# A change to a kernel

A Trainium2 kernel in Tile for eight cores. Each change is traced through the code before it is run; then its result is given, and at the end why.

## The inputs

From the reference program:

~~~python
kernel_name = 'mk_conv_preact_d2_conv_nchw384_e232f1'
def setup_float32(seed: int = 0):
    np.random.seed(seed)
    _w = jnp.asarray
    def _rec_inputs():
        import jax
        import jax.numpy as jnp
        _gk = jax.random.key(0)
        x = -0.0001538 + 1 * jax.random.normal(jax.random.fold_in(_gk, 1), (16, 384, 32, 32), jnp.float32)
        return x
    x = _rec_inputs()
    def _L0_conv_setup():
        import jax, jax.numpy as jnp
        import numpy as np
        B, C, H, W = (16, 384, 32, 32)
        NUM_HEADS = 8
        HEAD_DIM = C // NUM_HEADS
        SCALE = HEAD_DIM ** (-0.5)
        key = jax.random.key(0)
        k0, k1, k2, k3 = jax.random.split(key, 4)
        s = 0.02
        return {'x': jax.random.normal(k0, (B, C, H, W), dtype=jnp.float32), 'w_qkv': jax.random.normal(k1, (3 * C, C), dtype=jnp.float32) * s, 'w_proj': jax.random.normal(k2, (C, C), dtype=jnp.float32) * s, 'b_proj': jax.random.normal(k3, (C,), dtype=jnp.float32) * s}
    _L0_conv_all = _L0_conv_setup()
    _L0_conv_in = {k: v for k, v in _L0_conv_all.items() if k in ('w_qkv', 'w_proj', 'b_proj', )}
    del _L0_conv_all
    def _L1_conv_setup():
        import jax, jax.numpy as jnp
        import numpy as np
        STRIDE = 1
        PAD = 3
        def _dwconv(x, w, stride, pad):
            C = x.shape[1]
            return jax.lax.conv_general_dilated(x, w, window_strides=(stride, stride), padding=[(pad, pad), (pad, pad)], dimension_numbers=('NCHW', 'OIHW', 'NCHW'), feature_group_count=C)
        key = jax.random.key(0)
        k1, k2 = jax.random.split(key)
        x = jax.random.normal(k1, (16, 384, 64, 64), dtype=jnp.float32)
        k_sz = 7
        fan_out = 1 * k_sz * k_sz
        std = np.sqrt(2.0 / fan_out).astype(np.float32)
        weight = jax.random.normal(k2, (384, 1, k_sz, k_sz), dtype=jnp.float32) * std
        return {'x': x, 'weight': weight}
    _L1_conv_all = _L1_conv_setup()
    _L1_conv_in = {k: v for k, v in _L1_conv_all.items() if k in ('weight', )}
    del _L1_conv_all
    return {
        "x": x,
        "L0_conv_w_qkv": _L0_conv_in["w_qkv"],
        "L0_conv_w_proj": _L0_conv_in["w_proj"],
        "L0_conv_b_proj": _L0_conv_in["b_proj"],
        "L1_conv_weight": _L1_conv_in["weight"],
    }
def setup_inputs():
    return {k: jnp.asarray(v).astype(jnp.bfloat16) for k, v in setup_float32(0).items()}
~~~

## The kernel

This version passes the check below.

~~~python
import concourse.bass as bass
import concourse.tile as tile
from concourse import mybir
from concourse.masks import make_identity
from concourse.replica_groups import get_cc_xor_peer_info
BF = mybir.dt.bfloat16
I32 = mybir.dt.int32
F32 = mybir.dt.float32
ALU = mybir.AluOpType
AF = mybir.ActivationFunctionType
AX = mybir.AxisListType
POOL = mybir.EngineType.Pool
SP = mybir.EngineType.SP
PSUM = bass.MemoryType.PSUM
DRAM = bass.MemoryType.DRAM
C, N, D, NH = 384, 1024, 48, 8
G = [list(range(8))]
SCALE = D ** -0.5
EPS = 1e-5
LO, HI = 1e-30, 1e30
HP = 4000
NOSYNC = mybir.DependencyInfo(mybir.DependencyClass.NoSync, mybir.DependencyReason.DATA)
PEE, ACTE, DVEE = mybir.EngineType.PE, mybir.EngineType.Activation, mybir.EngineType.DVE
def input_shard_spec():
    return {
        "x": (("core_a", "core_b", "hbm"), None, None, None),
        "L1_conv_weight": (("core_a", "core_b", "hbm"), None, None, None),
    }
def bc(ap, shape):
    return ap.broadcast_to(shape)
def kernel(tc, ins, outs):
    nc = tc.nc
    V, S, T, P = nc.vector, nc.scalar, nc.tensor, nc.gpsimd
    x, wqkv, wproj = ins["x"], ins["L0_conv_w_qkv"], ins["L0_conv_w_proj"]
    bproj, wconv = ins["L0_conv_b_proj"], ins["L1_conv_weight"]
    out = outs[0]
    from contextlib import ExitStack
    with ExitStack() as es:
        cst = es.enter_context(tc.tile_pool(name="cst", bufs=1))
        wk = es.enter_context(tc.tile_pool(name="wk", bufs=2))
        ps = es.enter_context(tc.tile_pool(name="ps", bufs=2, space=PSUM))
        dr = es.enter_context(tc.tile_pool(name="dr", bufs=1, space=DRAM))
        S.preload_act_table_set("natural_log_exp_and_others")
        xr = []
        for i in range(2):
            t = cst.tile([128, 3, N], BF, name=f"xr{i}")
            xr.append(t)
        xv = [x[i].rearrange("(t p) h w -> p t (h w)", p=128) for i in range(2)]
        for t in range(3):
            nc.sync.dma_start(out=xr[0][:, t], in_=xv[0][:, t])
        wraw = wk.tile([128, 9, C], BF, tag="gt", name="wraw")
        nc.scalar.dma_start(out=wraw[:], in_=wqkv[:, :].rearrange("(t p) c -> p t c", p=128))
        wpraw = wk.tile([128, 3, C], BF, tag="send", bufs=1, name="wpraw")
        nc.scalar.dma_start(out=wpraw[:], in_=wproj[:, :].rearrange("(t p) c -> p t c", p=128))
        nc.sync.dma_start(out=xr[1][:], in_=xv[1])
        biasb = cst.tile([128, C], BF, name="biasb")
        nc.scalar.dma_start(out=biasb[:], in_=bproj[:].partition_broadcast(128))
        cw = cst.tile([48, 49], BF, name="cw")
        nc.scalar.dma_start(out=cw[:], in_=wconv[:, :, :, :].rearrange("c o h w -> c (o h w)"))
        ident = cst.tile([128, 128], BF, name="ident")
        make_identity(nc, ident[:])
        ones1 = cst.tile([128, 1], BF, name="ones1")
        V.memset(ones1[:], 1.0)
        Gm = cst.tile([128, 3, C], F32, name="Gm")
        P.memset(Gm[:], 1.0)
        for t in range(3):
            g3 = Gm[:, t].rearrange("p (g j) -> p g j", j=12)
            P.affine_select(out=g3, in_=g3, pattern=[[-12, 32], [0, 12]], compare_op=ALU.is_ge,
                            fill=0.0, base=128 * t, channel_multiplier=1)
            P.affine_select(out=g3, in_=g3, pattern=[[12, 32], [0, 12]], compare_op=ALU.is_ge,
                            fill=0.0, base=11 - 128 * t, channel_multiplier=-1)
        S4 = cst.tile([48, 4], F32, name="S4")
        P.memset(S4[:], 1.0 / (12 * N))
        P.affine_select(out=S4[:], in_=S4[:], pattern=[[-12, 4]], compare_op=ALU.is_ge,
                        fill=0.0, base=0, channel_multiplier=1)
        P.affine_select(out=S4[:], in_=S4[:], pattern=[[12, 4]], compare_op=ALU.is_ge,
                        fill=0.0, base=11, channel_multiplier=-1)
        ones48 = cst.tile([48, 128], F32, name="ones48")
        V.memset(ones48[:], 1.0)
        onesf = cst.tile([128, 1], F32, name="onesf")
        V.memset(onesf[:], 1.0)
        mhalf = cst.tile([128, 1], F32, name="mhalf")
        V.memset(mhalf[:], -0.5)
        bank = ps.tile([128, 512], F32, tag="bank", bufs=1, name="bank")
        T.matmul(bank[:, 0:128], ident[:], ident[:], start=True, stop=True, skip_group_check=True)
        WqT = cst.tile([128, 3, 4, 128], BF, name="WqT")
        WkT = cst.tile([128, 3, 4, 128], BF, name="WkT")
        WvT = cst.tile([128, 3, C], BF, name="WvT")
        WpT = cst.tile([128, 3, C], BF, name="WpT")
        V.memset(WqT[:], 0.0)
        V.memset(WkT[:], 0.0)
        def wtr(q3):
            for k in range(3):
                pt = ps.tile([128, 3, 128], BF, tag="mm", name="pt")
                for j in range(3):
                    src = wraw[:, q3 * 3 + j] if q3 < 3 else wpraw[:, j]
                    T.transpose(pt[:, j], src[:, 128 * k:128 * k + 128], ident[:])
                flat = pt[:].rearrange("p a b -> p (a b)")
                if q3 < 2:
                    dst = (WqT, WkT)[q3][:, k].rearrange("p a (h z) -> p (a h) z", z=64)[:, :, 0:48]
                    S.copy(dst, flat.rearrange("p (h d) -> p h d", d=48))
                else:
                    S.copy((WvT if q3 == 2 else WpT)[:, k], flat)
        xh = []
        def gn1(i):
            st = wk.tile([128, 3, 2, 6], F32, tag="bnst", name="st")
            mv = wk.tile([128, 3, 2], F32, tag="bnmv", name="mv")
            for t in range(3):
                for h in range(2):
                    V.bn_stats(st[:, t, h], xr[i][:, t, 512 * h:512 * h + 512])
                V.bn_aggr(mv[:, t], st[:, t])
            e2 = wk.tile([128, 3, 2], F32, tag="bne2", name="e2")
            V.tensor_tensor(e2[:, :, 1], mv[:, :, 0], mv[:, :, 0], ALU.mult)
            V.tensor_tensor(e2[:, :, 1], e2[:, :, 1], mv[:, :, 1], ALU.add)
            V.tensor_copy(e2[:, :, 0], mv[:, :, 0])
            pg = ps.tile([128, 3, 2], F32, tag="mm", name="pg")
            for t2 in range(3):
                srcs = [t for t in range(3) if abs(t - t2) <= 1]
                for n_, t in enumerate(srcs):
                    T.matmul(pg[:, t2], Gm[:, t, 128 * t2:128 * t2 + 128], e2[:, t],
                             start=(n_ == 0), stop=(n_ == len(srcs) - 1))
            gs = wk.tile([128, 3, 2], F32, tag="gs", name="gs")
            V.tensor_scalar(gs[:], pg[:], 1.0 / 12, None, ALU.mult)
            ab = wk.tile([128, 2, 3], F32, tag="ab", name="ab")
            V.tensor_tensor(ab[:, 0], gs[:, :, 0], gs[:, :, 0], ALU.mult)
            V.tensor_tensor(ab[:, 0], gs[:, :, 1], ab[:, 0], ALU.subtract)
            rsqrt(ab[:, 0], ab[:, 0], i == 1)
            V.tensor_tensor(ab[:, 1], gs[:, :, 0], ab[:, 0], ALU.mult)
            V.tensor_scalar(ab[:, 1], ab[:, 1], -1.0, None, ALU.mult)
            xt = wk.tile([128, 3, N], BF, tag="xh", bufs=1, name="xt")
            for t in range(3):
                if i == 0 and t == 1:
                    S.activation(xt[:, t], xr[i][:, t], AF.Identity, bias=ab[:, 1, t:t + 1], scale=ab[:, 0, t:t + 1])
                    continue
                V.tensor_scalar(xt[:, t], xr[i][:, t], ab[:, 0, t:t + 1], ab[:, 1, t:t + 1], ALU.mult, ALU.add)
            return xt
        def rsqrt(o, v, pool=False):
            V.tensor_scalar(o, v, 0.0, EPS, ALU.max, ALU.add)
            if pool:
                P.tensor_tensor(o, o, bc(mhalf[:], [128, o.shape[1]]), ALU.pow)
                return
            S.activation(o, o, AF.Ln)
            S.activation(o, o, AF.Exp, scale=-0.5)
        W49 = cst.tile([48, 4, 49], F32, name="W49")
        Wpad = wk.tile([48, 64, 15], BF, tag="pe", bufs=4, name="Wpad")
        V.memset(Wpad[:], 0.0)
        def rot(dst, src):
            d3 = W49[:, dst].rearrange("c (a b) -> c a b", b=7)
            s3 = src.rearrange("c (a b) -> c a b", b=7)
            for i in range(7):
                P.tensor_copy(d3[:, i, :], s3[:, :, 6 - i])
        Tz = cst.tile([128, 48, 12, 32], BF, name="Tz")
        def toeplitz():
            P.tensor_copy(W49[:, 0], cw[:])
            rot(1, W49[:, 0])
            P.tensor_tensor(W49[:, 0], W49[:, 0], W49[:, 1], ALU.add)
            rot(1, W49[:, 0])
            rot(2, W49[:, 1])
            P.tensor_tensor(W49[:, 0], W49[:, 0], W49[:, 2], ALU.add)
            P.tensor_scalar(Wpad[:, 28:35, 4:11].rearrange("c x y -> c y x"),
                            W49[:, 0].rearrange("c (y x) -> c y x", x=7), 0.25, 0.0, ALU.mult, ALU.add)
            wd = dr.tile([48, 64 * 15], BF, name="wd")
            nc.sync.dma_start(out=wd[:], in_=Wpad[:].rearrange("c x y -> c (x y)"))
            we = dr.tile([32, 48, 484], BF, name="we")
            wdap = wd[:]
            nc.sync.dma_start(out=we[:].rearrange("x c u -> c x u"),
                              in_=bass.AP(wdap.tensor, wdap.offset + 31 * 15, [[960, 48], [-15, 32], [1, 484]]))
            CH = 16
            for c0 in range(0, 48, CH):
                stg = wk.tile([128, CH, 480], BF, tag="gt", name="stg")
                for yi in range(4):
                    nc.sync.dma_start(out=stg[32 * yi:32 * yi + 32], in_=we[:, c0:c0 + CH, 3 - yi:483 - yi])
                for cc in range(CH):
                    P.tensor_copy(Tz[:, c0 + cc], stg[:, cc].rearrange("p (x u) -> p u x", u=15)[:, 0:12, :])
        qT = {}
        kT = {}
        Vt = [None]
        Ot = {}
        def qk_proj(i, xt, p):
            for nm, W, lst in (("q", WqT, qT), ("k", WkT, kT)):
                dst = wk.tile([128, N], BF, tag=f"{nm}{p}", bufs=2, name=f"{nm}T")
                for h in range(2):
                    pp = ps.tile([128, 512], F32, tag="mm", name="pp")
                    for k in range(3):
                        T.matmul(pp[:], W[:, k, p], xt[:, k, 512 * h:512 * h + 512], start=(k == 0), stop=(k == 2))
                    if i == 0 and p == 0 and nm == "q":
                        S.copy(dst[:, 512 * h:512 * h + 512], pp[:])
                    else:
                        V.tensor_copy(dst[:, 512 * h:512 * h + 512], pp[:])
                lst[i, p] = dst
        def v_proj(i, xt):
            vt = wk.tile([128, 8, 8, 49], BF, tag="vt", name="vt")
            P.memset(vt[:, :, :, 48:49], 1.0)
            for m in range(8):
                pp = ps.tile([128, 512], F32, tag="mm", name="pp")
                for k in range(3):
                    T.matmul(pp[:, 0:C], xt[:, k, 128 * m:128 * m + 128], WvT[:, k], start=(k == 0), stop=(k == 2))
                V.tensor_copy(vt[:, m, :, 0:48], pp[:, 0:C].rearrange("p (h d) -> p h d", d=48))
            return vt
        def attn(i, nh, p, vt, O, rall):
            av = ps.tile([128, 4, 2, 49], F32, tag="av", bufs=1, name="av")
            for m in range(8):
                sp = ps.tile([128, 2, 512], F32, tag="s", name="sp")
                for a in range(2):
                    T.matmul(sp[:, a], kT[i, p][64 * a:64 * a + 48, 128 * m:128 * m + 128],
                             qT[i, p][64 * a:64 * a + 48, 512 * nh:512 * nh + 512], start=True, stop=True)
                pe = wk.tile([128, 2, 512], BF, tag="pe", bufs=4, name="pe")
                S.activation(pe[:], sp[:], AF.Exp, scale=SCALE)
                for a in range(2):
                    for n_ in range(4):
                        lm = T.matmul(av[:, n_, a], pe[:, a, 128 * n_:128 * n_ + 128], vt[:, m, 2 * p + a],
                                 start=(m == 0 and a == 0 and n_ == 0), stop=(m == 7), skip_group_check=True)
            rc = rall[:, nh, p]
            av8 = av[:].rearrange("p n a d -> p (n a) d")
            V.reciprocal(rc, av8[:, :, 48])
            V.tensor_tensor(O[:, :, 96 * p:96 * p + 96].rearrange("p n (a d) -> p n a d", d=48),
                            av[:, :, :, 0:48],
                            bc(rc.rearrange("p (n a) -> p n a", a=2).unsqueeze(3), [128, 4, 2, 48]), ALU.mult)
            return lm
        def flags(halves, rall, col):
            h0, hn = halves[0], len(halves)
            ok = wk.tile([128, 64], F32, tag="ok", name="ok")
            r2 = rall[:, h0:h0 + hn].rearrange("p h a b -> p (h a b)")
            V.tensor_scalar(ok[:, 0:32 * hn], r2, LO, None, ALU.is_ge)
            V.scalar_tensor_tensor(ok[:, 0:32 * hn], r2, HI, ok[:, 0:32 * hn], ALU.is_le, ALU.mult)
            os_ = wk.tile([128, 1], F32, tag="os_", name="os_")
            V.reduce_sum(os_[:], ok[:, 0:32 * hn], axis=AX.X)
            pf = bank[0:1, col:col + 1]
            T.matmul(pf, os_[:], onesf[:], start=False, stop=True, skip_group_check=True)
            of = wk.tile([1, 2], F32, tag="of", name="of")
            V.tensor_copy(of[:, 0:1], pf)
            return of
        def guard(i, halves, vt, Os, of, after):
            hn = len(halves)
            oi = wk.tile([1, 1], I32, tag="oi", name="oi")
            if after is None:
                V.tensor_copy(oi[:], of[:, 0:1])
            else:
                V.tensor_scalar(of[:, 1:2], after, 0.0, None, ALU.is_ge)
                V.tensor_tensor(oi[:], of[:, 0:1], of[:, 1:2], ALU.max)
            cnt = nc.values_load(oi[0:1, 0:1], engines=[PEE, ACTE, DVEE], min_val=0, max_val=4096 * hn)
            with tc.If(cnt < 4096 * hn, preferred_fallthrough_block=False):
                for nh in halves:
                    for n_ in range(4):
                        for h in range(8):
                            p, a = h // 2, h % 2
                            n0 = 512 * nh + 128 * n_
                            sp = ps.tile([128, 2, 512], F32, tag="s", name="sp")
                            for hf in range(2):
                                T.matmul(sp[:, hf], qT[i, p][64 * a:64 * a + 48, n0:n0 + 128],
                                         kT[i, p][64 * a:64 * a + 48, 512 * hf:512 * hf + 512], start=True, stop=True)
                            mx = wk.tile([128, 2], F32, tag="mx", name="mx")
                            V.reduce_max(mx[:, 0:1], sp[:].rearrange("p a b -> p (a b)"), axis=AX.X)
                            V.tensor_scalar(mx[:, 1:2], mx[:, 0:1], -SCALE, None, ALU.mult)
                            pe = wk.tile([128, 2, 512], BF, tag="pe", bufs=4, name="pe")
                            S.activation(pe[:], sp[:], AF.Exp, scale=SCALE, bias=mx[:, 1:2])
                            pt = ps.tile([128, 8, 128], BF, tag="mm", name="pt")
                            pf2 = pe[:].rearrange("p a b -> p (a b)")
                            for m in range(8):
                                T.transpose(pt[:, m], pf2[:, 128 * m:128 * m + 128], ident[:])
                            pT = wk.tile([128, 8, 128], BF, tag="pe", bufs=4, name="pT")
                            V.tensor_copy(pT[:], pt[:])
                            av = ps.tile([128, 4, 2, 49], F32, tag="av", bufs=1, name="av")
                            for m in range(8):
                                T.matmul(av[:, 0, 0], pT[:, m], vt[:, m, h], start=(m == 0), stop=(m == 7))
                            V.reciprocal(mx[:, 0:1], av[:, 0, 0, 48:49])
                            V.tensor_scalar(Os[nh][:, n_, 48 * h:48 * h + 48], av[:, 0, 0, 0:48], mx[:, 0:1], None, ALU.mult)
        def post(i, nh, O, send, stps, tiles):
            for n_ in tiles:
                nt = 4 * nh + n_
                pt = ps.tile([128, 3, 128], BF, tag="mm", name="pt")
                for k in range(3):
                    T.transpose(pt[:, k], O[:, n_, 128 * k:128 * k + 128], ident[:])
                ot = wk.tile([128, 3, 128], BF, tag="ot", name="ot")
                V.tensor_copy(ot[:], pt[:])
                pp = ps.tile([128, 512], F32, tag="mm", name="pp")
                for k in range(3):
                    T.matmul(pp[:, 0:C], ot[:, k], WpT[:, k], start=(k == 0), stop=False, skip_group_check=True)
                for k in range(3):
                    T.matmul(pp[:, 128 * k:128 * k + 128], xr[i][:, k, 128 * nt:128 * nt + 128], ident[:],
                             start=False, stop=(k == 2), skip_group_check=True)
                V.tensor_tensor(send[:, :, 0, nt], pp[:, 0:C].rearrange("p (r c) -> p r c", c=48),
                                biasb[:].rearrange("p (r c) -> p r c", c=48), ALU.add)
                y = send[:, :, 0, nt]
                y2 = wk.tile([128, C], BF, tag="y2", name="y2")
                if i == 1 and nh == 1:
                    S.activation(y2[:].rearrange("p (r c) -> p r c", c=48), y, AF.Square)
                else:
                    (V if i else P).tensor_tensor(y2[:].rearrange("p (r c) -> p r c", c=48), y, y, ALU.mult)
                for k in range(8):
                    T.matmul(stps[0:48, k:k + 1], send[:, k, 0, nt], ones1[:],
                             start=False, stop=(nt == 7), skip_group_check=True)
                    T.matmul(stps[0:48, 8 + k:9 + k], y2[:, 48 * k:48 * k + 48], ones1[:],
                             start=False, stop=(nt == 7), skip_group_check=True)
        def post_tail(O, send, stps):
            ots, ys = [], []
            for n_ in range(4):
                pt = ps.tile([128, 3, 128], BF, tag="mm", name="pt")
                for k in range(3):
                    T.transpose(pt[:, k], O[:, n_, 128 * k:128 * k + 128], ident[:])
                ot = wk.tile([128, 3, 128], BF, tag="ott", bufs=4, name="ot")
                (S.copy if n_ % 2 else V.tensor_copy)(ot[:], pt[:])
                ots.append(ot)
            for j in range(2):
                pp = ps.tile([128, 2, 512], F32, tag="s", name="pp")
                for n_ in range(2):
                    nt = 4 + 2 * j + n_
                    for k in range(3):
                        T.matmul(pp[:, n_, 128 * k:128 * k + 128], xr[1][:, k, 128 * nt:128 * nt + 128], ident[:],
                                 start=(k == 0), stop=False, skip_group_check=True)
                    for k in range(3):
                        T.matmul(pp[:, n_, 0:C], ots[2 * j + n_][:, k], WpT[:, k], start=False, stop=(k == 2),
                                 skip_group_check=True)
                    V.tensor_tensor(send[:, :, 0, nt], pp[:, n_, 0:C].rearrange("p (r c) -> p r c", c=48),
                                    biasb[:].rearrange("p (r c) -> p r c", c=48), ALU.add)
                    y2 = wk.tile([128, C], BF, tag="ott", bufs=4, name="y2")
                    S.activation(y2[:].rearrange("p (r c) -> p r c", c=48), send[:, :, 0, nt], AF.Square)
                    ys.append(y2)
            for n_ in range(4):
                for k in range(8):
                    T.matmul(stps[0:48, k:k + 1], send[:, k, 0, 4 + n_], ones1[:],
                             start=False, stop=(n_ == 3), skip_group_check=True)
                for k in range(8):
                    T.matmul(stps[0:48, 8 + k:9 + k], ys[n_][:, 48 * k:48 * k + 48], ones1[:],
                             start=False, stop=(n_ == 3), skip_group_check=True)
        def finish(i, send, stps):
            sc = wk.tile([48, 2, 8, 4], F32, tag="sc", name="sc")
            V.tensor_tensor(sc[:], bc(stps[0:48, 0:16].rearrange("p (s r) -> p s r", s=2).unsqueeze(3), [48, 2, 8, 4]),
                            bc(S4[:].unsqueeze(1).unsqueeze(1), [48, 2, 8, 4]), ALU.mult)
            pg = ps.tile([128, 2, 32], F32, tag="mm", name="pg")
            T.matmul(pg[:].rearrange("p a b -> p (a b)"), ones48[:], sc[:].rearrange("p s r g -> p (s r g)"),
                     start=True, stop=True)
            m_ = wk.tile([128, 2, 32], F32, tag="m_", name="m_")
            V.tensor_copy(m_[:], pg[:])
            r_ = wk.tile([128, 32], F32, tag="r_", name="r_")
            V.tensor_tensor(r_[:], m_[:, 0], m_[:, 0], ALU.mult)
            V.tensor_tensor(r_[:], m_[:, 1], r_[:], ALU.subtract)
            rsqrt(r_[:], r_[:], i == 0)
            for r in range(8):
                yv = send[:, r, 0].rearrange("p b (g j) -> p b g j", j=12)
                zv = send[:, r, 1].rearrange("p b (g j) -> p b g j", j=12)
                mb = bc(m_[:, 0, 4 * r:4 * r + 4].unsqueeze(1).unsqueeze(3), [128, 8, 4, 12])
                rb = bc(r_[:, 4 * r:4 * r + 4].unsqueeze(1).unsqueeze(3), [128, 8, 4, 12])
                tmp = wk.tile([128, 8, 4, 12], BF, tag="ztmp", bufs=3, name="ztmp")
                E = P if r in (2, 5, 7) else V
                E.tensor_tensor(tmp[:], yv, mb, ALU.subtract)
                E.tensor_tensor(zv, tmp[:], rb, ALU.mult)
            rcv = wk.tile([128, 8, 2, 8, 48], BF, tag="rcv", bufs=1, name="rcv")
            with tc.collective(replica_groups=G, shared_outs=[rcv[:]], sems=1) as cc:
                (rv,) = cc.sems
                inc = cc.remote_dma_broadcast_einops(
                    rcv[:].rearrange("p r a b c -> p r (a b c)"), send[:].rearrange("p r a b c -> p r (a b c)"),
                    remote_sem=rv, rearrange="R p S f -> S p R f")
                cc.wait_inc(rv, inc, acquire=[rcv[:]])
            return rcv
        def new_gt():
            return wk.tile([128, 8, N], BF, tag="gt", bufs=2, name="gt")
        def conv(i, rcv, gt, g, after=None):
            z = rcv[:, :, 1]
            if True:
                o1 = wk.tile([128, 8, 8, 16], BF, tag="o1", name="o1")
                for hf in range(2):
                    pp = ps.tile([128, 8, 8, 8], F32, tag="mm", name="pc")
                    for c8 in range(8):
                        c = 16 * g + 8 * hf + c8
                        for n_, dl in enumerate((0, 1, -1)):
                            lo, hi = max(0, -dl), 8 - max(0, dl)
                            u = 4 - 4 * dl
                            mmi = T.matmul(pp[:, c8, :, lo:hi], Tz[:, c, u:u + 4, :].rearrange("p a b -> p (a b)"),
                                     z[:, :, lo + dl:hi + dl, c], start=(n_ == 0), stop=(n_ == 2),
                                     skip_group_check=True)
                            if after is not None:
                                tc.add_manual_dep(mmi.ins, after.ins.name, NOSYNC, reason="conv behind this unit")
                                after = None
                    V.tensor_tensor(o1[:, :, :, 8 * hf:8 * hf + 8],
                                    pp[:].rearrange("p c i b -> p b i c"),
                                    rcv[:, :, 0, :, 16 * g + 8 * hf:16 * g + 8 * hf + 8].rearrange("p i b c -> p b i c"),
                                    ALU.add)
                pt = ps.tile([128, 8, 128], BF, tag="mm", name="pt")
                for b in range(8):
                    T.transpose(pt[:, b], o1[:, b].rearrange("p i c -> p (i c)"), ident[:])
                (S.copy if i else V.tensor_copy)(gt[:, 0], pt[:].rearrange("p b n -> p (b n)"))
        def peer(arm, r):
            k = (arm.logical % 8) ^ r
            return get_cc_xor_peer_info(arm.logical, k, node_id_4=arm.node_id_4)
        def gsend(cc, rv, gt, first):
            for arm in tc.SwitchCoreId([POOL], n=256):
                me = arm.logical % 8
                if me:
                    p = peer(arm, 0)
                    cc.remote_dma(gt[:, me], gt[:, 0], remote_sem=rv, pid=p.peer_pid,
                                  routing_id=p.peer_routing_id, dma_engine_mask=p.peer_dma_mask)
                else:
                    if first:
                        cc.wait_entry_barrier(synchronizes=first)
                    tot = 0
                    for q in range(1, 8):
                        pi = get_cc_xor_peer_info(arm.logical ^ q, q, node_id_4=arm.node_id_4)
                        tot += bin(pi.peer_dma_mask).count("1")
                    cc.wait_inc(rv, tot, acquire=[gt[:, 1:8]])
        def store(i, gt, g):
            for arm in tc.SwitchCoreId([SP], n=256):
                if arm.logical % 8:
                    continue
                for r in range(8):
                    c0 = 48 * r + 16 * g
                    ov = out[:, :, :, :].rearrange("(m i) c h w -> i m c (h w)", i=2)[i, :, c0:c0 + 16]
                    nc.sync.dma_start(out=ov, in_=gt[:, r])
        def gather2(i, rcv, befores):
            gt = [new_gt(), new_gt()]
            conv(i, rcv, gt[0], 0, befores[0])
            with tc.collective(replica_groups=G, shared_outs=[gt[0][:, 1:8], gt[1][:, 1:8]], sems=2,
                               alternate_barrier_sems=True) as cc:
                gsend(cc, cc.sems[0], gt[0], [gt[0][:, 1:8], gt[1][:, 1:8]])
                store(i, gt[0], 0)
                conv(i, rcv, gt[1], 1, befores[1])
                gsend(cc, cc.sems[1], gt[1], None)
            store(i, gt[1], 1)
        def gather1(i, rcv, before):
            gt = new_gt()
            conv(i, rcv, gt, 2, before)
            with tc.collective(replica_groups=G, shared_outs=[gt[:, 1:8]], sems=1, alternate_barrier_sems=True) as cc:
                gsend(cc, cc.sems[0], gt, [gt[:, 1:8]])
            store(i, gt, 2)
        def new_img(i):
            return dict(stps=bank[:, 128 + 16 * i:144 + 16 * i],
                        send=wk.tile([128, 8, 2, 8, 48], BF, tag="send", bufs=1, name="send"))
        def new_O():
            return wk.tile([128, 4, C], BF, tag="O", bufs=3, name="O")
        def new_r():
            return wk.tile([128, 2, 4, 8], F32, tag="rall", name="rall")
        xt0 = None
        wtr(0)
        wtr(1)
        xt0 = gn1(0)
        qk_proj(0, xt0, 0)
        wtr(2)
        vt0 = v_proj(0, xt0)
        toeplitz()
        wtr(3)
        O0, r0 = [new_O(), None], new_r()
        xt1 = None
        for u in range(8):
            nh, p = u // 4, u % 4
            if u == 4:
                O0[1] = new_O()
            with tc.high_priority(offset=HP):
                attn(0, nh, p, vt0, O0[nh], r0)
            if u < 3:
                qk_proj(0, xt0, u + 1)
            if u == 3:
                xt1 = gn1(1)
                qk_proj(1, xt1, 0)
            if u == 4:
                vt1 = v_proj(1, xt1)
            if 5 <= u:
                qk_proj(1, xt1, u - 4)
        i0 = new_img(0)
        O1, r1 = [None, None], new_r()
        st = {}
        with tc.high_priority(offset=HP):
            f0 = flags([0, 1], r0, 200)
        def bg(u):
            if u == 0:
                guard(0, [0, 1], vt0, O0, f0, r1[0:1, 0, 0, 0:1])
                post(0, 0, O0[0], i0["send"], i0["stps"], range(4))
            elif u == 1:
                post(0, 1, O0[1], i0["send"], i0["stps"], range(4))
                st["rcv"] = finish(0, i0["send"], i0["stps"])
            if u == 3:
                with tc.high_priority(offset=HP):
                    st["f1"] = flags([0], r1, 201)
            if u == 4:
                guard(1, [0], vt1, O1, st["f1"], r1[0:1, 1, 0, 0:1])
            if u == 5:
                gather2(0, st["rcv"], [last[4], last[5]])
            if u == 6:
                st["i1"] = new_img(1)
                post(1, 0, O1[0], st["i1"]["send"], st["i1"]["stps"], range(4))
            if u == 7:
                gather1(0, st["rcv"], last[6])
        last = {}
        for u in range(8):
            nh, p = u // 4, u % 4
            if p == 0:
                O1[nh] = new_O()
            with tc.high_priority(offset=HP):
                last[u] = attn(1, nh, p, vt1, O1[nh], r1)
            bg(u)
        i1 = st["i1"]
        guard(1, [1], vt1, O1, flags([1], r1, 202), None)
        post_tail(O1[1], i1["send"], i1["stps"])
        rcv = finish(1, i1["send"], i1["stps"])
        gather2(1, rcv, [None, None])
        gather1(1, rcv, None)
~~~

## The check

Each version is built for the chip and then run in the instruction-level simulator with its race detector on. The run must end, and the outputs must be finite and agree with the reference within bounds. A version can fail by a data race, a semaphore race, a deadlock, NaN or inf, wrong values, a read of memory that it has not written, or a refusal by the build. The simulator fills memory that was never written with NaN and refuses most reads of bytes that still belong to an earlier tile. Tile gives a tile its slot at its first write; tiles of one tag take their slots in the order in which the code first writes them, while other ready work may be reordered; a deadlock over slots is found when the kernel is built.

## Change 1, to the kernel above

~~~diff
--- before.py
+++ after.py
@@ -19,6 +19,7 @@
 EPS = 1e-5
 LO, HI = 1e-30, 1e30
 HP = 4000
+PAY = 784
 NOSYNC = mybir.DependencyInfo(mybir.DependencyClass.NoSync, mybir.DependencyReason.DATA)
 PEE, ACTE, DVEE = mybir.EngineType.PE, mybir.EngineType.Activation, mybir.EngineType.DVE
 def input_shard_spec():
@@ -217,54 +218,40 @@
                             av[:, :, :, 0:48],
                             bc(rc.rearrange("p (n a) -> p n a", a=2).unsqueeze(3), [128, 4, 2, 48]), ALU.mult)
             return lm
-        def flags(halves, rall, col):
-            h0, hn = halves[0], len(halves)
+        def flags(rall, send):
             ok = wk.tile([128, 64], F32, tag="ok", name="ok")
-            r2 = rall[:, h0:h0 + hn].rearrange("p h a b -> p (h a b)")
-            V.tensor_scalar(ok[:, 0:32 * hn], r2, LO, None, ALU.is_ge)
-            V.scalar_tensor_tensor(ok[:, 0:32 * hn], r2, HI, ok[:, 0:32 * hn], ALU.is_le, ALU.mult)
+            r2 = rall[:].rearrange("p h a b -> p (h a b)")
+            V.tensor_scalar(ok[:], r2, LO, None, ALU.is_ge)
+            V.scalar_tensor_tensor(ok[:], r2, HI, ok[:], ALU.is_le, ALU.mult)
             os_ = wk.tile([128, 1], F32, tag="os_", name="os_")
-            V.reduce_sum(os_[:], ok[:, 0:32 * hn], axis=AX.X)
-            pf = bank[0:1, col:col + 1]
-            T.matmul(pf, os_[:], onesf[:], start=False, stop=True, skip_group_check=True)
-            of = wk.tile([1, 2], F32, tag="of", name="of")
-            V.tensor_copy(of[:, 0:1], pf)
-            return of
-        def guard(i, halves, vt, Os, of, after):
-            hn = len(halves)
-            oi = wk.tile([1, 1], I32, tag="oi", name="oi")
-            if after is None:
-                V.tensor_copy(oi[:], of[:, 0:1])
-            else:
-                V.tensor_scalar(of[:, 1:2], after, 0.0, None, ALU.is_ge)
-                V.tensor_tensor(oi[:], of[:, 0:1], of[:, 1:2], ALU.max)
-            cnt = nc.values_load(oi[0:1, 0:1], engines=[PEE, ACTE, DVEE], min_val=0, max_val=4096 * hn)
-            with tc.If(cnt < 4096 * hn, preferred_fallthrough_block=False):
-                for nh in halves:
-                    for n_ in range(4):
-                        for h in range(8):
-                            p, a = h // 2, h % 2
-                            n0 = 512 * nh + 128 * n_
-                            sp = ps.tile([128, 2, 512], F32, tag="s", name="sp")
-                            for hf in range(2):
-                                T.matmul(sp[:, hf], qT[i, p][64 * a:64 * a + 48, n0:n0 + 128],
-                                         kT[i, p][64 * a:64 * a + 48, 512 * hf:512 * hf + 512], start=True, stop=True)
-                            mx = wk.tile([128, 2], F32, tag="mx", name="mx")
-                            V.reduce_max(mx[:, 0:1], sp[:].rearrange("p a b -> p (a b)"), axis=AX.X)
-                            V.tensor_scalar(mx[:, 1:2], mx[:, 0:1], -SCALE, None, ALU.mult)
-                            pe = wk.tile([128, 2, 512], BF, tag="pe", bufs=4, name="pe")
-                            S.activation(pe[:], sp[:], AF.Exp, scale=SCALE, bias=mx[:, 1:2])
-                            pt = ps.tile([128, 8, 128], BF, tag="mm", name="pt")
-                            pf2 = pe[:].rearrange("p a b -> p (a b)")
-                            for m in range(8):
-                                T.transpose(pt[:, m], pf2[:, 128 * m:128 * m + 128], ident[:])
-                            pT = wk.tile([128, 8, 128], BF, tag="pe", bufs=4, name="pT")
-                            V.tensor_copy(pT[:], pt[:])
-                            av = ps.tile([128, 4, 2, 49], F32, tag="av", bufs=1, name="av")
-                            for m in range(8):
-                                T.matmul(av[:, 0, 0], pT[:, m], vt[:, m, h], start=(m == 0), stop=(m == 7))
-                            V.reciprocal(mx[:, 0:1], av[:, 0, 0, 48:49])
-                            V.tensor_scalar(Os[nh][:, n_, 48 * h:48 * h + 48], av[:, 0, 0, 0:48], mx[:, 0:1], None, ALU.mult)
+            V.reduce_sum(os_[:], ok[:], axis=AX.X)
+            V.tensor_copy(send["raw"][:, :, 768:769], bc(os_[:].unsqueeze(1), [128, 8, 1]))
+        def attn_max(i, halves, vt, Os):
+            for nh in halves:
+                for n_ in range(4):
+                    for h in range(8):
+                        p, a = h // 2, h % 2
+                        n0 = 512 * nh + 128 * n_
+                        sp = ps.tile([128, 2, 512], F32, tag="s", name="sp")
+                        for hf in range(2):
+                            T.matmul(sp[:, hf], qT[i, p][64 * a:64 * a + 48, n0:n0 + 128],
+                                     kT[i, p][64 * a:64 * a + 48, 512 * hf:512 * hf + 512], start=True, stop=True)
+                        mx = wk.tile([128, 2], F32, tag="mx", name="mx")
+                        V.reduce_max(mx[:, 0:1], sp[:].rearrange("p a b -> p (a b)"), axis=AX.X)
+                        V.tensor_scalar(mx[:, 1:2], mx[:, 0:1], -SCALE, None, ALU.mult)
+                        pe = wk.tile([128, 2, 512], BF, tag="pe", bufs=4, name="pe")
+                        S.activation(pe[:], sp[:], AF.Exp, scale=SCALE, bias=mx[:, 1:2])
+                        pt = ps.tile([128, 8, 128], BF, tag="mm", name="pt")
+                        pf2 = pe[:].rearrange("p a b -> p (a b)")
+                        for m in range(8):
+                            T.transpose(pt[:, m], pf2[:, 128 * m:128 * m + 128], ident[:])
+                        pT = wk.tile([128, 8, 128], BF, tag="pe", bufs=4, name="pT")
+                        V.tensor_copy(pT[:], pt[:])
+                        av = ps.tile([128, 4, 2, 49], F32, tag="av", bufs=1, name="av")
+                        for m in range(8):
+                            T.matmul(av[:, 0, 0], pT[:, m], vt[:, m, h], start=(m == 0), stop=(m == 7))
+                        V.reciprocal(mx[:, 0:1], av[:, 0, 0, 48:49])
+                        V.tensor_scalar(Os[nh][:, n_, 48 * h:48 * h + 48], av[:, 0, 0, 0:48], mx[:, 0:1], None, ALU.mult)
         def post(i, nh, O, send, stps, tiles):
             for n_ in tiles:
                 nt = 4 * nh + n_
@@ -323,7 +310,8 @@
                 for k in range(8):
                     T.matmul(stps[0:48, 8 + k:9 + k], ys[n_][:, 48 * k:48 * k + 48], ones1[:],
                              start=False, stop=(n_ == 3), skip_group_check=True)
-        def finish(i, send, stps):
+        def finish(i, im):
+            send, stps = im["send"], im["stps"]
             sc = wk.tile([48, 2, 8, 4], F32, tag="sc", name="sc")
             V.tensor_tensor(sc[:], bc(stps[0:48, 0:16].rearrange("p (s r) -> p s r", s=2).unsqueeze(3), [48, 2, 8, 4]),
                             bc(S4[:].unsqueeze(1).unsqueeze(1), [48, 2, 8, 4]), ALU.mult)
@@ -345,14 +333,15 @@
                 E = P if r in (2, 5, 7) else V
                 E.tensor_tensor(tmp[:], yv, mb, ALU.subtract)
                 E.tensor_tensor(zv, tmp[:], rb, ALU.mult)
-            rcv = wk.tile([128, 8, 2, 8, 48], BF, tag="rcv", bufs=1, name="rcv")
-            with tc.collective(replica_groups=G, shared_outs=[rcv[:]], sems=1) as cc:
+            raw = wk.tile([128, 8, PAY], BF, tag="rcv", bufs=1, name="rcv")
+            with tc.collective(replica_groups=G, shared_outs=[raw[:]], sems=1) as cc:
                 (rv,) = cc.sems
-                inc = cc.remote_dma_broadcast_einops(
-                    rcv[:].rearrange("p r a b c -> p r (a b c)"), send[:].rearrange("p r a b c -> p r (a b c)"),
-                    remote_sem=rv, rearrange="R p S f -> S p R f")
-                cc.wait_inc(rv, inc, acquire=[rcv[:]])
-            return rcv
+                inc = cc.remote_dma_broadcast_einops(raw[:], im["raw"][:], remote_sem=rv, rearrange="R p S f -> S p R f")
+                cc.wait_inc(rv, inc, acquire=[raw[:]])
+            fl = wk.tile([128, 1], F32, tag="fl", name="fl")
+            V.reduce_sum(fl[:], raw[:, :, 768], axis=AX.X)
+            T.matmul(bank[0:1, 400:401], fl[:], onesf[:], start=False, stop=True, skip_group_check=True)
+            return raw[:, :, 0:768].rearrange("p r (a b c) -> p r a b c", a=2, b=8)
         def new_gt():
             return wk.tile([128, 8, N], BF, tag="gt", bufs=2, name="gt")
         def conv(i, rcv, gt, g, after=None):
@@ -422,14 +411,16 @@
             with tc.collective(replica_groups=G, shared_outs=[gt[:, 1:8]], sems=1, alternate_barrier_sems=True) as cc:
                 gsend(cc, cc.sems[0], gt, [gt[:, 1:8]])
             store(i, gt, 2)
+        def new_send():
+            raw = wk.tile([128, 8, PAY], BF, tag="send", bufs=1, name="send")
+            return dict(raw=raw, send=raw[:, :, 0:768].rearrange("p r (a b c) -> p r a b c", a=2, b=8))
         def new_img(i):
-            return dict(stps=bank[:, 128 + 16 * i:144 + 16 * i],
-                        send=wk.tile([128, 8, 2, 8, 48], BF, tag="send", bufs=1, name="send"))
+            return dict(stps=bank[:, 128 + 16 * i:144 + 16 * i], i=i,
+                        **new_send())
         def new_O():
             return wk.tile([128, 4, C], BF, tag="O", bufs=3, name="O")
         def new_r():
             return wk.tile([128, 2, 4, 8], F32, tag="rall", name="rall")
-        xt0 = None
         wtr(0)
         wtr(1)
         xt0 = gn1(0)
@@ -450,36 +441,28 @@
                 qk_proj(0, xt0, u + 1)
             if u == 3:
                 xt1 = gn1(1)
+            if u == 5:
                 qk_proj(1, xt1, 0)
-            if u == 4:
+            if u == 6:
                 vt1 = v_proj(1, xt1)
-            if 5 <= u:
-                qk_proj(1, xt1, u - 4)
         i0 = new_img(0)
         O1, r1 = [None, None], new_r()
-        st = {}
-        with tc.high_priority(offset=HP):
-            f0 = flags([0, 1], r0, 200)
+        flags(r0, i0)
+        st, last = {}, {}
         def bg(u):
-            if u == 0:
-                guard(0, [0, 1], vt0, O0, f0, r1[0:1, 0, 0, 0:1])
-                post(0, 0, O0[0], i0["send"], i0["stps"], range(4))
-            elif u == 1:
-                post(0, 1, O0[1], i0["send"], i0["stps"], range(4))
-                st["rcv"] = finish(0, i0["send"], i0["stps"])
-            if u == 3:
+            if u < 3:
                 with tc.high_priority(offset=HP):
-                    st["f1"] = flags([0], r1, 201)
-            if u == 4:
-                guard(1, [0], vt1, O1, st["f1"], r1[0:1, 1, 0, 0:1])
-            if u == 5:
-                gather2(0, st["rcv"], [last[4], last[5]])
-            if u == 6:
+                    qk_proj(1, xt1, u + 1)
+            if u in (0, 1):
+                post(0, u, O0[u], i0["send"], i0["stps"], range(4))
+            elif u == 2:
+                st["rcv"] = finish(0, i0)
+            elif u == 4:
+                st["gt"] = gather2(0, st["rcv"], [last[3], last[4]])
                 st["i1"] = new_img(1)
                 post(1, 0, O1[0], st["i1"]["send"], st["i1"]["stps"], range(4))
-            if u == 7:
-                gather1(0, st["rcv"], last[6])
-        last = {}
+            elif u == 6:
+                gather1(0, st["rcv"], last[5])
         for u in range(8):
             nh, p = u // 4, u % 4
             if p == 0:
@@ -488,8 +471,23 @@
                 last[u] = attn(1, nh, p, vt1, O1[nh], r1)
             bg(u)
         i1 = st["i1"]
-        guard(1, [1], vt1, O1, flags([1], r1, 202), None)
         post_tail(O1[1], i1["send"], i1["stps"])
-        rcv = finish(1, i1["send"], i1["stps"])
+        flags(r1, i1)
+        rcv = finish(1, i1)
         gather2(1, rcv, [None, None])
         gather1(1, rcv, None)
+        oi = wk.tile([1, 1], I32, tag="oi", name="oi")
+        V.tensor_copy(oi[:], bank[0:1, 400:401])
+        full = 2 * 8 * 128 * 64
+        cnt = nc.values_load(oi[0:1, 0:1], min_val=0, max_val=full)
+        with tc.If(cnt < full, preferred_fallthrough_block=False):
+            for i in range(2):
+                Os = [new_O(), new_O()]
+                attn_max(i, [0, 1], (vt0, vt1)[i], Os)
+                im = new_img(i + 2)
+                V.memset(im["raw"][:, :, 768:769], 0.0)
+                for nh in range(2):
+                    post(i, nh, Os[nh], im["send"], im["stps"], range(4))
+                rcv = finish(i, im)
+                gather2(i, rcv, [None, None])
+                gather1(i, rcv, None)
~~~

### Trace

1. Hunks in order.
 - `PAY = 784`: a row width in bf16 elements.
 - `flags(rall, send)`: drops the `bank` columns 200..202 and the `of` tile; writes a count into `send["raw"][:, :, 768:769]`.
 - `guard` becomes `attn_max`, without `values_load` and `If`; tags s, mx, pe, mm, av.
 - `finish(i, im)`: tile `raw` [128, 8, 784] in tag "rcv"; the broadcast sends `im["raw"][:]`; new tag "fl"; a matmul into `bank[0:1, 400:401]`; returns a view of columns 0:768.
 - `new_send`/`new_img`: tag "send" holds [128, 8, 784].
 - Schedule: `qk_proj(1, xt1, 0)` at u=5, `v_proj` at u=6, projections 1..3 in `bg(0..2)`, `finish(0)` at 2, `gather2` at 4, `gather1` at 6.
 - Tail: one `values_load` on `oi`, one `If` with a full recompute for both images.

2. Names and arguments. `flags(r0, i0)` passes the dict, and `send["raw"]` exists through `**new_send()`. `finish(0, i0)` unpacks `im["send"], im["stps"]`. `st["gt"]` takes None and is never read. `gather2` at u=4 uses `last[3], last[4]`, both set, since `attn` runs before `bg(u)`; `gather1` at u=6 uses `last[5]`. Every name resolves.

3. Are image 1's projections ready for its attention? `attn(1, 0, 0)` needs `qT[1,0]`, made at u=5 of the first loop. `attn(1, 0, 1)` at u=1 needs p=1, written in `bg(0)`; p=2 in `bg(1)`, p=3 in `bg(2)`; u=4..7 reuse all four. `vt1` comes from u=6. `xt1` has tag "xh" with one slot: its first write waits for the last reader of `xt0`, `qk_proj(0, xt0, 3)` at u=2, traced before `gn1(1)` at u=3. Each q/k tag has two slots for two images, so the fallback can still read both.

4. Slots of O, rcv, send. O has three: O0[0], O0[1], O1[0]; O1[1] at u=4 takes the slot of O0[0], whose last reader is `post(0, 0, ...)` in `bg(0)`. "rcv" has one: image 0's last reader is `gather1` in `bg(6)`, traced before `finish(1)`. "send" has one: `wpraw` first, last read by `wtr(3)`, then image 0 up to `finish(0)` in `bg(2)`, then image 1 from `bg(4)`. No cycle appears in this order.

5. Count arithmetic. `os_` is at most 64, exact in bf16. Each core puts it in all eight rows; `reduce_sum` over eight received values gives 512 per partition, and the matmul with `onesf` sums 128 of them to 65536. Two images give 131072, and `full = 2 * 8 * 128 * 64` is 131072. The sum is in F32, so no rounding arises.

6. Does column 400 start clean? The only start=True matmul on `bank` is the initial one into 0:128. The Trainium skill's PSUM page says such a matmul clears the written bits of the whole 2 KiB bank on the quadrants written; all four are written here. The first matmul into 400 therefore overwrites and the second adds. Columns 160..191 for `new_img(2)` and `new_img(3)` are also clear. The accumulation closes as correct.

7. Operands. `V.tensor_copy` of an F32 [128, 1, 1] broadcast into eight bf16 elements at stride 784 is an SBUF write at a 2-byte multiple. `oi` reads PSUM as F32 through Vector, which may read it. The matmul of `fl` and `onesf` is F32 by F32 from SBUF into one row. These are legal.

8. Space. A row grows from 768 to 784 elements: 12288 to 12544 bytes per partition in each of "send" and "rcv", 512 bytes in all, plus tiny "fl" tiles. The printed total is not formed; the growth is small.

9. Who writes all of `im["raw"]` before the broadcast? Row r covers elements 784r to 784r+783.
 - `post` writes `send[:, :, 0, nt]`, nt = 0..7: elements 0..383 of each row.
 - `finish` writes `zv` for r = 0..7: elements 384..767.
 - `flags` writes element 768 alone, `768:769`.
 - Elements 769..783, fifteen per row, have no writer. No memset of `raw` stands in `new_send`, `new_img` or `flags`.

10. Does the broadcast read those fifteen? `cc.remote_dma_broadcast_einops(raw[:], im["raw"][:], ...)` takes the entire tile, f = 784. For r=0 elements 769..783 are bytes 1538..1567 of the slot. `wpraw` had the same slot with 3 × 384 × 2 = 2304 bytes per partition, so these bytes still hold `wpraw`. For r=1 they are bytes 3106..3135, past `wpraw`; no other tile in the printed code uses tag "send", so they were never written and hold NaN. The DMA source thus includes both kinds. The simulator refuses the read of an earlier tile's bytes.

11. Could the gap be harmless because no consumer reads it? On the receiving side `raw[:, :, 768]` and the 0:768 view skip it, so NaN would not reach an output. The source read itself is still made by every core in `finish(0)`, and the check faults that read whatever is done with the value. The earlier code sent [128, 8, 2, 8, 48], whose two middle halves were both written completely, so this hole is new.

12. Remaining places. The `If` body contains collectives; its count is a sum over all cores, so all cores take one branch. Whether the builder accepts a collective there is not shown, and the Trainium skill does not say. With normal inputs the body is skipped. `tensor_scalar` bounds on `ok` keep F32. The removed `values_load` waits guarded only the branch; `post` after attention is ordered through the O tiles.

13. Weighing. The unwritten payload tail is read on every schedule, in the first `finish`, before any output of image 0 exists. The acceptance of collectives inside the `If` is an open builder question without a line against it. The forecast is a refused read of unwritten or stale bytes at the first broadcast.

Verdict before the run: it reads memory that it has not written, or goes out of bounds (chance of passing: 8 in 100).

### Result

The version read memory that it had not written, or went out of bounds.

~~~text
concourse.bass_interp.WorkerFailure: Worker process crashed during simulation: 6 (exit code 1)
Worker 6 raised RuntimeError: Attempt to read data for sbuf tensor send_1435 (id: 120) accessed memory that's potentially conflicting with
- wpraw_113 (line 54, id: 9)
~~~

## Trying a fix

Steps 9 and 10 found it: send_1435 (id 120) is the 784-wide `raw`, and wpraw_113 (line 54, id 9) is the slot's earlier tile, still under elements 769..783. A memset of 768:PAY in `new_send` covers every image, the fallback included, before the counts are written.

~~~diff
--- before.py
+++ after.py
@@ -414,4 +414,5 @@
         def new_send():
             raw = wk.tile([128, 8, PAY], BF, tag="send", bufs=1, name="send")
+            V.memset(raw[:, :, 768:PAY], 0.0)
             return dict(raw=raw, send=raw[:, :, 0:768].rearrange("p r (a b c) -> p r a b c", a=2, b=8))
         def new_img(i):
~~~

Elements 0..383 come from `post`, 384..767 from `finish`, and 768..783 now from the memset, over which `flags` puts its count. No space is added. The memset becomes the first write of each send tile, at places where the slot's earlier users are already traced. The run reached the simulator, so the build took the collectives in the `If`. What stays open is a race, a deadlock or a wrong branch that the first broadcast hid. Chance of passing: 73 in 100.

The patched version passed the check.

The run confirms that the send tile's source read is no longer refused; the patched version was not run on a chip. The memset cures the fault at the price of one more Vector write per image and gives up no part of the change. In the recompute the run does not prove it, since nothing shows that branch taken. "still under elements 769..783" holds for row 0 alone: the gaps of rows 1 to 7 lie past the 2304 bytes of `wpraw`.

## Why change 1 failed

The rule stands with the check: the simulator refuses most reads of bytes that still belong to an earlier tile, and fills memory never written with NaN. It applies to the source of this send, whatever the receiver does with the bytes. Before the change `post`, `post_tail` and `finish` wrote both halves of each 768-element row, so the whole-tile broadcast had no gap.

Only the checker objects: the receiver uses `raw[:, :, 768]` and `raw[:, :, 0:768]`, so the stray elements would be moved and ignored on a chip.

The trace in hindsight. The forecast was right, and steps 9 and 10 decided it.

Step 9 names `post` alone as the writer of elements 0..383 for nt = 0..7, and the text of the fix repeats it. That holds for image 0 and for the recompute; for image 1 outside the recompute `post` writes nt = 0..3 and `post_tail` writes nt = 4..7. The elements are still all written, so the forecast does not change.

The doubt in step 12 about collectives inside the `If` is settled as far as building goes: the failing version reached simulation, and the patched version, with the same collectives, passed. Whether the recompute branch ran is not shown.

To carry over. When a payload tile is widened and sent whole, whether or not its slot is reused, check that every element of the new width has a writer before the send, even padding that no receiver uses.
